# A change to a kernel

A Trainium2 kernel in raw Bass. Each change is traced through the code before it is run; then its result is given, and at the end why.

## The inputs

From the reference program:

~~~python
kernel_name = 'mk_adaln_d1_jaxref_r4_f00bca'
_drawn_inputs = setup_inputs
def setup_inputs(seed: int=0):
    np.random.seed(seed)
    _w = jnp.asarray
    def _L0_attn_setup():
        import jax, jax.numpy as jnp
        import numpy as np
        EPS = 1e-08
        def _combine(c1, c2):
            a1, b1 = c1
            a2, b2 = c2
            return (a1 * a2, a2 * b1 + b2)
        key = jax.random.key(seed)
        ks = jax.random.split(key, 5)
        B, S, D = (4, 512, 256)
        H = 2 * D
        x = jax.random.normal(ks[0], (B, S, D), dtype=jnp.float32)
        rms_scale = jnp.ones((D,), dtype=jnp.float32)
        split_scale = jax.random.uniform(ks[1], (D,), dtype=jnp.float32)
        W_K = jax.random.normal(ks[2], (D, H), dtype=jnp.float32) * D ** (-0.5)
        W_ugg = jax.random.normal(ks[3], (D, 3 * H), dtype=jnp.float32) * D ** (-0.5)
        W_out = jax.random.normal(ks[4], (H, D), dtype=jnp.float32) * H ** (-0.5)
        return {'x': x, 'rms_scale': rms_scale, 'split_scale': split_scale, 'W_K': W_K, 'W_ugg': W_ugg, 'W_out': W_out}
    _L0_attn_in = _L0_attn_setup()
    def _L0_ffn_setup():
        import jax, jax.numpy as jnp
        import numpy as np
        N_EMBED = 256
        FFN_HIDDEN = 1024
        NUM_EXPERTS = 8
        TOP_K = 2
        key = jax.random.key(seed)
        ks = jax.random.split(key, 8)
        d, f, E = (N_EMBED, FFN_HIDDEN, NUM_EXPERTS)
        s_d = 1.0 / np.sqrt(d)
        s_f = 1.0 / np.sqrt(f)
        return {'x': jax.random.normal(ks[0], (2, 512, d), dtype=jnp.float32), 'Wg': jax.random.uniform(ks[1], (d, E), jnp.float32, -s_d, s_d), 'bg': jax.random.uniform(ks[2], (E,), jnp.float32, -s_d, s_d), 'W1': jax.random.uniform(ks[3], (E, d, f), jnp.float32, -s_d, s_d), 'b1': jax.random.uniform(ks[4], (E, f), jnp.float32, -s_d, s_d), 'W2': jax.random.uniform(ks[5], (E, f, d), jnp.float32, -s_f, s_f), 'b2': jax.random.uniform(ks[6], (E, d), jnp.float32, -s_f, s_f)}
    _L0_ffn_in = _L0_ffn_setup()
    _L0_c = _w((lambda *s: np.random.randn(*s).astype(np.float32) * 0.05)(4, 256))
    _L0_wmod = _w((lambda *s: np.random.randn(*s).astype(np.float32) * 0.05)(256, 6 * 256) * 256 ** (-0.5))
    _d = {'L0_attn_x': _L0_attn_in['x'], 'L0_attn_rms_scale': _L0_attn_in['rms_scale'], 'L0_attn_split_scale': _L0_attn_in['split_scale'], 'L0_attn_W_K': _L0_attn_in['W_K'], 'L0_attn_W_ugg': _L0_attn_in['W_ugg'], 'L0_attn_W_out': _L0_attn_in['W_out'], 'L0_ffn_Wg': _L0_ffn_in['Wg'], 'L0_ffn_bg': _L0_ffn_in['bg'], 'L0_ffn_W1': _L0_ffn_in['W1'], 'L0_ffn_b1': _L0_ffn_in['b1'], 'L0_ffn_W2': _L0_ffn_in['W2'], 'L0_ffn_b2': _L0_ffn_in['b2'], 'L0_c': _L0_c, 'L0_wmod': _L0_wmod}
    _x0 = _d['L0_attn_x']
    _d['L0_attn_x'] = jax.random.normal(jax.random.fold_in(jax.random.key(seed), 1), (4, 1024, 256), dtype=_x0.dtype)
    del _x0
    return _d
def setup_inputs(seed=0):
    import zlib
    import numpy as np
    out = dict(_drawn_inputs(seed))
    spreads = {'L0_attn_rms_scale': (1.0, 0.6)}
    factors = {'L0_attn_split_scale': 4.433,
     'L0_attn_W_K': 8.0,
     'L0_ffn_bg': 8.0,
     'L0_ffn_b1': 25.42,
     'L0_ffn_b2': 8.0}
    for name, (base, spread) in spreads.items():
        noise = np.random.default_rng([zlib.crc32(name.encode()), seed]).standard_normal(out[name].shape)
        drawn = base * np.exp(spread * noise) if base else spread * noise
        out[name] = jnp.asarray(drawn.astype(out[name].dtype))
    for name, factor in factors.items():
        out[name] = (out[name] * factor).astype(out[name].dtype)
    return out
~~~

## The kernel

This version passes the check below. Parts that the changes do not touch are left out, as marked.

~~~python
from contextlib import ExitStack
import concourse.bass as bass
from concourse import mybir
F32 = mybir.dt.float32
F32R = mybir.dt.float32r
BF16 = mybir.dt.bfloat16
I32 = mybir.dt.int32
ALU = mybir.AluOpType
ACT = mybir.ActivationFunctionType
AX = mybir.AxisListType.X
D = 256
H = 512
E = 8
# ... lines 14 to 18 left out
DW = D + MW
NG = 8
NB = 4
TOK = NG * T
CAP = TOK
MAGIC = 0x5F3759DF
KINDS = (("k_ready", 0), ("in_gated", 2), ("scanned", 1), ("o_gated", 3))
# ... lines 26 to 32 stand in the diff
    "hx_ready", "main_done", "in_gated", "k_ready", "out_gated", "u_gated", "w_ready", "scanned",
    "o_gated", "projected", "x2_ready", "x2_stored0", "x2_stored1",
    "x2_summed", "x2_mean", "x2_squared", "x2_stats", "x2_scaled", "x2_scaled_last", "h2_ready", "h2_ready_last", "h2_turned", "h2t_copied", "logits_done",
    "chosen", "ranked", "ranks_read", "places_ready", "sent0", "sent1", "sent2", "counted", "late_ready",
    "total_counted", "counts_ready", "gate_diff", "gate_sigmoid", "weights_ready", "pad_places", "pads_sent0",
    "pads_sent1", "few_ready", "pads_done", "meta_made", "meta_copied", "gb_loaded", "tick_pool", "tick_sp",
    "raw_loaded0", "raw_loaded1", "split_high1", "split_high2", "split_low1", "split_low2", "rows_loaded",
    "rows_turned", "rows_high", "rows_low", "layer1_done", "gelu_done", "hidden_low", "layer2_done", "y_taken",
    "y_ready", "y_sent0", "y_sent1", "dve_a", "dve_b", "dve_c", "act_own", "pool_own",
)
def build(nc, x, rms, split, W_K, W_ugg, W_out, Wg, bg, W1, b1, W2, b2, c, wmod, out):
# ... lines 44 to 50 left out
    with ExitStack() as ctx:
        def sb(stack, name, shape, dt=F32):
            return stack.enter_context(nc.sbuf_tensor(name, shape, dt))
        h2all = sb(ctx, "h2all", [128, 4 * NG, DW])
# ... lines 55 to 57 left out
        ident = sb(ctx, "ident", [128, 128])
        upper = sb(ctx, "upper", [128, 128], BF16)
        ones = sb(ctx, "ones", [128, 128], BF16)
        zcol = sb(ctx, "zcol", [128, 1])
# ... lines 62 to 69 left out
        iof = sb(ctx, "iof", [128, 210])
# ... lines 71 to 84 left out
        selb = sb(ctx, "selb", [128, 4, E], BF16)
        csum = sb(ctx, "csum", [128, E], BF16)
# ... lines 87 to 93 left out
        nf = sb(ctx, "nf", [128, 2, E])
        few = sb(ctx, "few", [128, 1], I32)
        gl = sb(ctx, "gl", [128, 1])
        lateint = sb(ctx, "lateint", [1, 1], I32)
        ncmp = sb(ctx, "ncmp", [128, 2, E, 14])
# ... lines 99 to 104 stand in the diff
        yb = [ctx.enter_context(nc.psum_tensor(f"yb{i}", [128, 512], F32)) for i in range(2)]
        with ExitStack() as p1:
            WH = sb(p1, "WH", [128, 2, 2048], F32R)
# ... lines 108 to 146 left out
        b2b = x2f.rearrange("p (e d) -> p e d", e=E)
# ... lines 148 to 156 left out
        thr = iof[:, 64:176].rearrange("p (e m) -> p e m", e=E)
# ... lines 158 to 161 left out
        S = {name: ctx.enter_context(nc.semaphore("s_" + name)) for name in SEMAPHORES}
        own = {"dve_a": 0, "dve_b": 0, "dve_c": 0, "act_own": 0, "pool_own": 0}
        def past(e, name, n):
            if n > 0:
                e.wait_ge(S[name], n)
        def bc(ap, j):
            return ap.unsqueeze(1).to_broadcast([128, j, ap.shape[-1]])
        def link(e, ins, name):
            own[name] += 1
            ins.then_inc(S[name], 1)
            e.wait_ge(S[name], own[name])
        def lk(e, ins, name):
            own[name] += 1
            n = own[name]
            ins.then_inc(S[name], 1)
            yield
            e.wait_ge(S[name], n)
        def weave(*chains):
            live = list(chains)
            while live:
                for chain in list(live):
                    if next(chain, "done") == "done":
                        live.remove(chain)
        def mod(b, n):
            return mb[:, b % 3, n * D:(n + 1) * D]
# ... lines 187 to 201 left out
        def split_low(e, n, q):
            r = slice(q * 512, (q + 1) * 512)
            e.wait_ge(S["split_high1" if q < 4 else "split_high2"], 4 * n + q % 4 + 1)
            e.tensor_tensor(SL[n % 2][:, r], wraw[n % 2][:, r], SH[n % 2][:, r].bitcast(F32), ALU.subtract)\
                .then_inc(S["split_low1" if q < 5 else "split_low2"], 1)
        def split_done(e, n):
            e.wait_ge(S["split_low1"], 5 * (n + 1))
            e.wait_ge(S["split_low2"], 3 * (n + 1))
        def counts_of(e):
            rs = [e.alloc_register(f"counts{h}") for h in range(2)]
            for h in range(2):
                e.reg_load(rs[h], kpk[0:1, h:h + 1])
            return rs
# ... lines 215 to 244 left out
        def sp_program(e):
# ... lines 246 to 254 left out
            e.dma_start(vrow[0:64, :], b1.rearrange("e (f p) -> (e f) p", p=128)).then_inc(S["vec_loaded"], 16)
            e.dma_start(vrow[64:66, :], rms.rearrange("(c p) -> c p", p=128)).then_inc(S["vec_loaded"], 16)
            e.dma_start(vrow[66:68, :], split.rearrange("(c p) -> c p", p=128)).then_inc(S["vec_loaded"], 16)
            e.dma_start(vrow[68:76, :], c.rearrange("b (c p) -> (b c) p", p=128)).then_inc(S["vec_loaded"], 16)
# ... lines 259 to 265 left out
            e.dma_start(wg[:, :, :], Wg.rearrange("(c p) n -> p c n", p=128)).then_inc(S["gate_loaded"], 16)
            e.dma_start(bgb[:, :], bg.partition_broadcast(128)).then_inc(S["gate_loaded"], 16)
# ... lines 268 to 272 left out
            e.dma_start(mb[:, 0, 2 * D:6 * D], modd[0, 2 * D:6 * D].partition_broadcast(128))\
                .then_inc(S["mod_loaded0"], 16)
            for b in range(1, 3):
                e.dma_start(mb[:, b, :], modd[b, :].partition_broadcast(128)).then_inc(S[f"mod_loaded{b}"], 16)
# ... lines 277 to 282 left out
            def store_x2(g):
                e.wait_ge(S["x2_ready"], g + 1)
                e.dma_start(rows(out_rows, g), x2b[:, g % 2, :, :]).then_inc(S[f"x2_stored{g % 2}"], 16)
            for g in range(NG):
                if g == 3:
                    e.wait_ge(S["h2_ready"], 2)
                    e.dma_start(mb[:, 0, :], modd[3, :].partition_broadcast(128)).then_inc(S["mod_loaded0"], 16)
                if g + 3 < NG:
                    e.wait_ge(S["hx_ready"], g + 1)
# ... lines 292 to 307 stand in the diff
                due("rows_turned", 2)
                due("meta_copied", 1)
# ... lines 310 to 318 left out
            with e.If_ne(r_late, 0):
                e.wait_ge(S["sent2"], 16 * 8 * 2)
                e.wait_ge(S["counts_ready"], 1)
# ... lines 322 to 324 left out
            for n in range(E):
# ... lines 326 to 333 left out
                    e.reg_add(r_pos, r_pos, 128)
                    return Xd[bass.ds(e.snap(r_at, min_val=0, max_val=E * CAP - 128), 128), :]
# ... lines 336 to 341 stand in the diff
                        split_done(e, n)
                        load_w1(n + 2)
                if n == 0:
# ... lines 345 to 350 stand in the diff
                if n + 2 < E:
                    load_w2(n + 2)
            load(lambda j: Xd[0:128, :])
        def pool_program(e):
            e.memset(ident[:, :], 0.0).then_inc(S["const_made"], 1)
            e.memset(upper[:, :], 1.0).then_inc(S["const_made"], 1)
            e.memset(ones[:, :], 1.0).then_inc(S["const_made"], 1)
            e.memset(zcol[:, :], 0.0).then_inc(S["const_made"], 1)
            e.wait_ge(S["const_made"], 4)
            e.affine_select(out=ident[:, :], in_=ident[:, :], compare_op=ALU.not_equal, fill=1.0, base=0,
                            pattern=[[-1, 128]], channel_multiplier=1).then_inc(S["const_made"], 1)
            e.affine_select(out=upper[:, :], in_=upper[:, :], compare_op=ALU.is_gt, fill=0.0, base=0,
                            pattern=[[1, 128]], channel_multiplier=-1).then_inc(S["const_made"], 1)
            e.memset(csum[:, :], 0.0).then_inc(S["const_made"], 1)
            e.memset(zfill, 0.0).then_inc(S["zero_made"], 1)
            e.iota(ioi[:, 0:32].rearrange("p (j e) -> p j e", j=4), [[0, 4], [1, E]], base=-8,
                   channel_multiplier=0).then_inc(S["iota_made"], 1)
            e.iota(ioi[:, 32:64].rearrange("p (j e) -> p j e", j=4), [[0, 4], [CAP, E]], base=0,
                   channel_multiplier=0).then_inc(S["iota_made"], 1)
            e.iota(ioi[:, 64:176].rearrange("p (e m) -> p e m", e=E), [[0, E], [TE, 14]], base=2 * TE,
                   channel_multiplier=0).then_inc(S["iota_made"], 1)
            e.iota(ioi[:, 176:178], [[128, 2]], base=-127, channel_multiplier=1).then_inc(S["iota_made"], 1)
            e.iota(ioi[:, 180:196].rearrange("p (j e) -> p j e", j=2), [[128, 2], [256, E]], base=E * CAP,
                   channel_multiplier=1).then_inc(S["iota_made"], 1)
            for i in range(E // 2):
                e.memset(p32[:, :, i], float(32 ** i)).then_inc(S["iota_made"], 1)
            e.iota(ioi[:, 178:180], [[128, 2]], base=0, channel_multiplier=0).then_inc(S["iota_made"], 1)
# ... lines 378 to 382 left out
            e.wait_ge(S["vec_copied"], 1)
            e.tensor_tensor(sv[:, :], vT[:, 64:66], vT[:, 66:68], ALU.mult).then_inc(S["scale_made"], 1)
            e.wait_ge(S["c_sigmoid"], 1)
            e.tensor_tensor(scT[:, :, :].rearrange("p c b -> p b c"), vT[:, 68:76].rearrange("p (b c) -> p b c", b=NB),
                            sgc[:, :].rearrange("p (b c) -> p b c", b=NB), ALU.mult).then_inc(S["c_silu"], 1)
            e.wait_ge(S["iota_made"], 6 + E // 2)
            e.tensor_copy(iof[:, 0:196], ioi[:, 0:196]).then_inc(S["iota_made"], 1)
            def token_columns():
                e.wait_ge(S["mod_made"], 5)
                e.wait_ge(S["pads_zeroed"], 16 * E)
                e.memset(h2all[:, :, D + 6:D + 8], 0.0).then_inc(S["meta_made"], 1)
# ... lines 394 to 397 left out
            def ln1_modulate(g):
# ... lines 399 to 406 left out
                e.tensor_tensor(hg, hg, bc(mod(b, 0), 4), ALU.add).then_inc(S["h_ready"], 1)
# ... lines 408 to 421 left out
            def ln2_modulate(g):
                b = g // 2
                e.wait_ge(S["x2_scaled"], g + 1)
                hv = h2all[:, 4 * g:4 * g + 4, 0:D]
                link(e, e.tensor_tensor(hv, hv, bc(mod(b, 4), 4), ALU.mult), "pool_own")
                e.tensor_tensor(hv, hv, bc(mod(b, 3), 4), ALU.add).then_inc(S["h2_ready"], 1)
            def send(g, half):
# ... lines 429 to 433 left out
                for j in range(4 * g + 2 * half, 4 * g + 2 * half + 2):
                    for p in (pos[:, 0, :], pos[:, 1, :]):
                        e.indirect_dma_start(out=Xd, out_offset=bass.IndirectOffsetOnAxis(ap=p[:, j:j + 1], axis=0),
                                             in_=h2all[:, j, :], in_offset=None).then_inc(S[name], 16)
            for g in range(NG):
# ... lines 439 to 455 left out
                    pads_put(e, 0)
                if g >= 2:
# ... lines 458 to 465 stand in the diff
            send(g, 1)
            rl, due = counter(e, "pool", ("y_ready", "meta_copied", "y_sent0", "y_sent1", "gb_loaded"))
            e.wait_ge(S["counts_ready"], 2)
            ks = counts_of(e)
# ... lines 470 to 479 left out
            e.wait_ge(S["x2_stored0"], 16 * (NG // 2))
            e.wait_ge(S["x2_stored1"], 16 * (NG // 2))
# ... lines 482 to 484 left out
            e.wait_ge(S["few_ready"], 1)
            r_few = e.alloc_register("pool_few")
            e.reg_load(r_few, few[0:1, 0:1])
# ... lines 488 to 492 left out
            for n in range(E):
                def tile(first, parts):
                    if first and n + 1 < E:
# ... lines 496 to 515 left out
        def act_program(e):
# ... lines 517 to 538 left out
            def ln1_xn(g):
                e.wait_ge(S["rms_ready"], g + 1)
                past(e, "xn_turned", 2 * g)
# ... lines 542 to 544 left out
            def xn_high(g):
                for k in range(2):
                    e.wait_ge(S["xn_turned"], 2 * g + k + 1)
                    past(e, "main_done", 16 * (g - 1))
                    e.activation(xh[:, g % 2, k, :], tp[k][:, :], ACT.Copy).then_inc(S["xn_high"], 1)
            def gates_in(g, hc):
                n = 4 * g + hc
                past(e, "scanned", n - 3)
                past(e, "k_ready", n - 3)
                link(e, e.activation(kb[:, hc, 0:1], kb[:, hc, T:T + 1] if g % 2 else zcol[:, :], ACT.Copy), "act_own")
# ... lines 555 to 557 left out
                past(e, "u_gated", n - 1)
# ... lines 559 to 563 left out
            def ln2_square(g):
                e.wait_ge(S["x2_mean"], g + 1)
                e.wait_ge(S["x2_ready"], g + 1)
                past(e, "x2_squared", g)
                for j in range(4):
                    i = e.activation(sqk[:, j, :], x2b[:, g % 2, j, :], ACT.Square, bias=sm2[:, 1, j:j + 1],
                                     accum_out=sm2[:, 2, j:j + 1])
                i.then_inc(S["x2_squared"], 1)
# ... lines 572 to 578 stand in the diff
            def h2t_copy(g):
                past(e, "logits_done", g)
                for k in range(2):
                    e.wait_ge(S["h2_turned"], 2 * g + k + 1)
                    e.activation(h2T[:, k, :], tp[k][:, :], ACT.Copy).then_inc(S["h2t_copied"], 1)
            def gate_sigmoid(g):
                e.wait_ge(S["gate_diff"], g + 1)
                past(e, "weights_ready", g)
                e.activation(sgw[:, :, :], exw[:, :, :], ACT.Sigmoid).then_inc(S["gate_sigmoid"], 1)
            e.wait_ge(S["const_made"], 4)
            e.activation(gl[:, :], zcol[:, :], ACT.Sigmoid)
            e.wait_ge(S["vec_turned"], 1)
            e.activation(vT[:, :], tp[0][:, 0:76], ACT.Copy).then_inc(S["vec_copied"], 1)
            e.wait_ge(S["vec_copied"], 1)
            e.activation(sgc[:, :], vT[:, 68:76], ACT.Sigmoid).then_inc(S["c_sigmoid"], 1)
# ... lines 594 to 604 left out
            for g in range(NG):
# ... lines 606 to 628 left out
                else:
                    ln2_scale(g - 1)
# ... lines 631 to 636 left out
            g = NG - 1
            h2t_copy(g - 1)
# ... lines 639 to 647 stand in the diff
                    due("rows_turned", 1)
                    e.activation(fh[:, k, :], tp[k][:, 0:TE], ACT.Copy).then_inc(S["rows_high"], 1)
# ... lines 650 to 658 stand in the diff
                    c_ = slice(0, 128 * parts)
                    for f in range(NF):
# ... lines 661 to 664 left out
                        e.activation(h32[:, f % 2, c_], mm[f % 4][:, c_], ACT.Gelu_apprx_tanh, bias=bias)
                        e.activation(hh[:, f, c_], mm[f % 4][:, c_], ACT.Gelu_apprx_tanh, bias=bias)\
                            .then_inc(S["gelu_done"], 1)
# ... lines 668 to 673 stand in the diff
                n = 4 * g + hc
                e.wait_ge(S["xn_low"], 2 * g + 2)
# ... lines 676 to 679 left out
                for q in range(2 * part, 2 * part + 2):
                    emptied, kind = KINDS[q]
                    past(e, emptied, n)
# ... lines 683 to 691 left out
            def turn_xn(g):
                e.wait_ge(S["xn_ready"], g + 1)
                e.wait_ge(S["vec_copied"], 1)
                past(e, "xn_low", 2 * g)
                past(e, "ranks_read", g - 2)
                for k in range(2):
                    for j in range(4):
                        i = e.transpose(tp[k][:, j * 128:(j + 1) * 128], xnb[:, j, k * 128:(k + 1) * 128], ident[:, :])
                    i.then_inc(S["xn_turned"], 1)
            def project(g, hc):
# ... lines 702 to 704 left out
                if hc == 0:
                    past(e, "x2_ready", g)
                for j in range(4):
                    i = e.matmul(yb[j // 2][:, (j % 2) * D:(j % 2 + 1) * D], og[:, n % 2, j * 128:(j + 1) * 128],
                                 wog[:, (g // 2) % 2, hc, :], start=(hc == 0 and j % 2 == 0), stop=(hc == 3),
                                 skip_group_check=True)
# ... lines 711 to 721 stand in the diff
            def logits(g):
                e.wait_ge(S["h2t_copied"], 2 * g + 2)
                e.wait_ge(S["gate_loaded"], 32)
# ... lines 725 to 732 left out
                i.then_inc(S["logits_done"], 1)
            def rank(g):
                e.wait_ge(S["chosen"], g + 1)
                past(e, "counted", g)
                e.wait_ge(S["const_made"], 7)
                flat = selb[:, :, :].rearrange("p j e -> p (j e)")
                if g >= NG - 2:
                    e.wait_ge(S["in_gated"], 4 * NG)
                    e.wait_ge(S["ranks_read"], g)
                o = at_places(g)
                e.matmul(o, upper[:, :], flat, start=True, stop=False, skip_group_check=True)
                for q in range(1, 4):
                    e.matmul(o[:, E * q:4 * E], ones[:, :], flat[:, 0:E * (4 - q)], start=False, stop=False,
                             skip_group_check=True)
                e.matmul(o, ones[:, :], bc(csum[:, :], 4), start=False, stop=True,
                         skip_group_check=True).then_inc(S["ranked"], 1)
            e.wait_ge(S["const_made"], 6)
            e.wait_ge(S["vec_loaded"], 64)
            e.transpose(tp[0][:, 0:76], vrow[:, :], ident[0:76, 0:76]).then_inc(S["vec_turned"], 1)
# ... lines 752 to 766 left out
            for g in range(NG):
# ... lines 768 to 778 left out
                if g >= 2:
                    rank(g - 2)
# ... lines 781 to 787 left out
                    turn_h2(g - 1)
                project(g, 2)
# ... lines 790 to 801 stand in the diff
                for k in range(2):
                    for j in range(2):
                        i = e.transpose(tp[k][:, j * 128:(j + 1) * 128], xin[:, j, k * 128:(k + 1) * 128], ident[:, :])
# ... lines 805 to 808 left out
            ks = []
            for n in range(E):
# ... lines 811 to 817 stand in the diff
                        for t, (a, b) in enumerate(((w1h, fh), (w1h, fl), (w1l, fh))):
                            i = e.matmul(mm[f % 4][:, 0:TE], a[:, k, f * 128:(f + 1) * 128], b[:, k, :],
                                         start=(k == 0 and t == 0), stop=(k == 1 and t == 2))
                    i.then_inc(S["layer1_done"], 1)
                def layer2(f, parts):
# ... lines 823 to 825 left out
                    for j in range(parts):
                        for t, (a, b) in enumerate(((hh, w2h), (hh, w2l), (hl, w2h))):
                            i = e.matmul(yb[0][:, j * D:(j + 1) * D], a[:, f, j * 128:(j + 1) * 128], b[:, f, :],
                                         start=(f == 0 and j == 0 and t == 0), stop=(f == NF - 1 and t == 2),
                                         skip_group_check=True)
                    i.then_inc(S["layer2_done"], 1)
                def tile(first, parts):
# ... lines 833 to 838 stand in the diff
                    if first and n == 0:
                        e.wait_ge(S["counts_ready"], 2)
                        ks.extend(counts_of(e))
# ... lines 842 to 844 left out
                tiles(e, ks, n, tile)
        def dve_program(e):
            def rsqrt(v, y, a):
                yield from lk(e, e.tensor_scalar(a.bitcast(I32), v.bitcast(I32), 1, None, ALU.logical_shift_right), "dve_a")
                yield from lk(e, e.tensor_scalar(y.bitcast(I32), a.bitcast(I32), -1, MAGIC, ALU.mult, ALU.add), "dve_a")
                for _ in range(3):
                    yield from lk(e, e.tensor_tensor(a, y, y, ALU.mult), "dve_a")
                    yield from lk(e, e.scalar_tensor_tensor(a, a, -0.5, v, ALU.mult, ALU.mult), "dve_a")
                    yield from lk(e, e.scalar_tensor_tensor(y, a, 1.5, y, ALU.add, ALU.mult), "dve_a")
            def moments(src, q, y, free, free_n, ready):
                for j in range(4):
                    i = e.bn_stats(bst[:, q, j, :], src[:, j, :])
                yield from lk(e, i, "dve_a")
                for j in range(4):
                    i = e.bn_aggr(mv[:, q, j, :], bst[:, q, j, :])
                yield from lk(e, i, "dve_a")
                v, a = nt[:, 2 * q, :], nt[:, 2 * q + 1, :]
                yield from lk(e, e.tensor_scalar(v, mv[:, q, :, 1], 1e-5, None, ALU.add), "dve_a")
                past(e, free, free_n)
# ... lines 864 to 872 left out
                yield from lk(e, e.tensor_scalar(v, ss[:, g % 2, :], 1.0 / D, 1e-34, ALU.mult, ALU.max), "dve_a")
                yield from rsqrt(v, y, a)
                yield from lk(e, e.tensor_tensor(d, v, y, ALU.mult), "dve_a")
                yield from lk(e, e.tensor_scalar(d, d, 1e-8, None, ALU.add), "dve_a")
# ... lines 877 to 918 left out
                    link(e, e.tensor_copy(cy[:, hc:hc + 1], ob[:, T - 1:T]), "dve_a")
            def add_y(g):
# ... lines 921 to 925 left out
                if g < NG - 1:
# ... lines 927 to 931 left out
                    i.then_inc(S["x2_ready"], 1)
                    e.wait_ge(S["x2_ready"], g + 1)
# ... lines 934 to 938 left out
                i.then_inc(S["x2_ready"], 1)
            def ln2_stats(g):
                e.wait_ge(S["x2_ready"], g + 1)
                if g < NG - 1:
                    y = rsn2[:, g % 2, :, :]
                    v, a = nt[:, 2, :], nt[:, 3, :]
                    e.wait_ge(S["x2_squared"], g + 1)
                    yield from lk(e, e.tensor_scalar(v, sm2[:, 2, :], 1.0 / D, 1e-5, ALU.mult, ALU.add), "dve_a")
                    past(e, "x2_scaled", g - 1)
                    yield from rsqrt(v, y[:, 0, :], a)
                    e.tensor_tensor(y[:, 1, :], sm2[:, 1, :], y[:, 0, :], ALU.mult).then_inc(S["x2_stats"], 1)
                    return
                yield from moments(x2b[:, g % 2, :, :], 1, rsn2[:, g % 2, :, :], "x2_scaled", g - 1, "x2_stats")
            def top2(g):
                e.wait_ge(S["logits_done"], g + 1)
                m1, m2 = mx1[:, :], mx2[:, :]
                sel1, sel2 = (sel[:, q, :, :] for q in range(2))
                def wide(v):
                    return v.unsqueeze(2).to_broadcast([128, 4, E])
                def first(src, mx, to):
                    yield from lk(e, e.tensor_tensor(rt[:, 0, :, :], src, wide(mx), ALU.is_equal), "dve_b")
                    yield from lk(e, e.tensor_tensor(rt[:, 0, :, :], rt[:, 0, :, :], em8, ALU.mult), "dve_b")
                    yield from lk(e, e.tensor_reduce(rmin[:, :], rt[:, 0, :, :], AX, ALU.min), "dve_b")
                    yield from lk(e, e.tensor_tensor(to, em8, wide(rmin[:, :]), ALU.is_equal), "dve_b")
                yield from lk(e, e.tensor_tensor(Lg[:, :, :], at_logits(g).rearrange("p (j e) -> p j e", j=4),
                                                 bc(bgb[:, :], 4), ALU.add), "dve_b")
                yield from lk(e, e.tensor_reduce(m1, Lg[:, :, :], AX, ALU.max), "dve_b")
                yield from first(Lg[:, :, :], m1, sel1)
                yield from lk(e, e.scalar_tensor_tensor(rt[:, 1, :, :], sel1, -3e38, Lg[:, :, :], ALU.mult, ALU.add), "dve_b")
                yield from lk(e, e.tensor_reduce(m2, rt[:, 1, :, :], AX, ALU.max), "dve_b")
                yield from first(rt[:, 1, :, :], m2, sel2)
                e.tensor_tensor(selb[:, :, :], sel1, sel2, ALU.add).then_inc(S["chosen"], 1)
                yield
                past(e, "weights_ready", g)
                e.tensor_tensor(exw[:, :, 0:E], Lg[:, :, :], wide(m1), ALU.subtract)
                yield
                e.tensor_tensor(exw[:, :, E], m2, m1, ALU.subtract).then_inc(S["gate_diff"], 1)
            def gate_weights(g):
                hm = h2all[:, 4 * g:4 * g + 4, :]
                e.wait_ge(S["gate_sigmoid"], g + 1)
                yield from lk(e, e.tensor_scalar(exw[:, :, :], sgw[:, :, :], -1.0, 1.0, ALU.mult, ALU.add), "dve_c")
                yield from lk(e, e.reciprocal(exw[:, :, :], exw[:, :, :]), "dve_c")
                yield from lk(e, e.tensor_tensor(exw[:, :, :], sgw[:, :, :], exw[:, :, :], ALU.mult), "dve_c")
                yield from lk(e, e.tensor_reduce(wsum[:, 0, :], exw[:, :, 0:E], AX, ALU.add), "dve_c")
                yield from lk(e, e.scalar_tensor_tensor(wsum[:, 1, :], wsum[:, 0, :], 1e-8, exw[:, :, E],
                                                        ALU.mult, ALU.add), "dve_c")
                yield from lk(e, e.tensor_scalar(wsum[:, 1, :], wsum[:, 1, :], 1.0, None, ALU.add), "dve_c")
                yield from lk(e, e.reciprocal(hm[:, :, D], wsum[:, 1, :]), "dve_c")
                e.tensor_tensor(hm[:, :, D + 1], exw[:, :, E], hm[:, :, D], ALU.mult).then_inc(S["weights_ready"], 1)
            def place(g):
                e.wait_ge(S["ranked"], g + 1)
                sel1, sel2 = (sel[:, q, :, :] for q in range(2))
                e.tensor_tensor(rt[:, 2, :, :], at_places(g).rearrange("p (j e) -> p j e", j=4), ebase, ALU.add)\
                    .then_inc(S["ranks_read"], 1)
                yield
                e.wait_ge(S["ranks_read"], g + 1)
                if g == NG - 2:
                    e.tensor_scalar(lateint[0:1, 0:1], rt[0:1, 2, 0, 0:1], float(TE), None, ALU.is_lt)\
                        .then_inc(S["late_ready"], 1)
                    yield
                yield from lk(e, e.tensor_tensor(rt[:, 3, :, :], rt[:, 2, :, :], sel1, ALU.mult), "dve_b")
                hm = h2all[:, 4 * g:4 * g + 4, :]
                e.wait_ge(S["meta_made"], 7)
                yield from lk(e, e.tensor_reduce(hm[:, :, D + 2], rt[:, 3, :, :], AX, ALU.add), "dve_b")
                yield from lk(e, e.tensor_tensor(rt[:, 3, :, :], rt[:, 2, :, :], sel2, ALU.mult), "dve_b")
# ... lines 1004 to 1009 stand in the diff
            def pads_go(n0, n1):
                t, x_, v = (prex[:, q, :, n0:n1] for q in range(1, 4))
                dmp = dump[:, :, n0:n1]
                link(e, e.tensor_tensor(t, x_, dmp, ALU.subtract), "dve_a")
                link(e, e.tensor_tensor(t, t, v, ALU.mult), "dve_a")
                link(e, e.tensor_tensor(t, t, dmp, ALU.add), "dve_a")
                e.tensor_scalar(prei[:, :, n0:n1], t, float(DW // MW), float(D // MW), ALU.mult, ALU.add)\
                    .then_inc(S["pad_places"], 1)
            def pads():
                x_, v = prex[:, 2, :, :], prex[:, 3, :, :]
                link(e, e.tensor_tensor(x_, rt[:, 2, 0:2, :], tq.unsqueeze(2).to_broadcast([128, 2, E]), ALU.subtract),
                     "dve_a")
                link(e, e.tensor_tensor(v, x_, ebase[:, 0:2, :], ALU.is_ge), "dve_a")
                link(e, e.scalar_tensor_tensor(v, selb[:, 0:2, :], 0.5, v, ALU.is_lt, ALU.mult), "dve_a")
                pads_go(0, 1)
            def pads_where():
                a, x_, v = (prex[:, q, :, :] for q in (0, 2, 3))
                link(e, e.tensor_tensor(a, ebase[:, 0:2, :], bc(nf[:, 0, :], 2), ALU.add), "dve_a")
                link(e, e.tensor_tensor(a, x_, a, ALU.is_ge), "dve_a")
                link(e, e.tensor_tensor(v, v, a, ALU.mult), "dve_a")
# ... lines 1030 to 1047 stand in the diff
            e.wait_ge(S["mod_made"], 2)
            e.tensor_copy(mb[:, 0, 0:D], yb[0][:, 0:D]).then_inc(S["mod0_copied"], 1)
            e.wait_ge(S["mod0_copied"], 2)
            e.wait_ge(S["x_scaled"], 1)
            link(e, e.tensor_tensor(hb[:, 0, :, :], hb[:, 0, :, :], bc(mod(0, 1), 4), ALU.mult), "dve_a")
            e.tensor_tensor(hb[:, 0, :, :], hb[:, 0, :, :], bc(mod(0, 0), 4), ALU.add).then_inc(S["h_ready"], 1)
            weights_low(0, 0)
            weights_low(0, 1)
            weave(ln1_norm(0))
# ... lines 1057 to 1059 left out
            for g in range(NG):
                if g == 0:
                    mod_guards()
                    weave(ln1_stats(1))
                elif g + 2 < NG:
                    weave(ln1_stats(g + 2), ln1_norm(g + 1))
                elif g + 1 < NG:
                    weave(ln1_norm(g + 1))
# ... lines 1068 to 1070 left out
                if g >= 2:
                    weave(top2(g - 2))
                recur(g, 1)
                if g == 0:
                    weave(ln1_norm(1), ln1_stats(2))
                weave(*([ln2_stats(g - 1)] if g >= 1 else []), *([place(g - 2), gate_weights(g - 2)] if g >= 2 else []))
                if g == 2:
                    pads()
                recur(g, 2)
                if g + 1 < NG:
                    xn_low(g + 1)
# ... lines 1082 to 1106 stand in the diff
            e.reg_mov(rl["dve_c"], own["dve_c"])
            def mark(ins):
                ins.then_inc(S["dve_c"], 1)
            def part():
                for k in range(2):
                    due("rows_high", 1)
                    e.tensor_tensor(fl[:, k, :], tp[k][:, 0:TE], fh[:, k, :].bitcast(F32), ALU.subtract)\
# ... lines 1114 to 1117 left out
            e.sem_inc(S["hidden_low"], 2)
            e.sem_inc(S["y_taken"], 1)
            e.reg_mov(rl["y_taken"], 1)
# ... lines 1121 to 1129 stand in the diff
                    small = {
                        1: lambda: e.tensor_tensor(a, at, nom[:, :].unsqueeze(2).to_broadcast([128, 2, 2]), ALU.is_ge),
                        2: lambda: e.scalar_tensor_tensor(b, at, float((n + 1) * CAP), a, ALU.is_lt, ALU.mult),
                        3: lambda: e.tensor_tensor(c_, b, xm[:, :, 0:2], ALU.mult),
                        4: lambda: e.tensor_reduce(wB[:, :], c_, AX, ALU.add),
# ... lines 1135 to 1137 left out
                    if first:
                        mark(e.tensor_scalar(nom[:, :], nom0, float(n * CAP), None, ALU.add))
                        due("dve_c", 1)
                    for f in range(NF):
# ... lines 1142 to 1149 left out
                        if first and n == 0 and f == 4:
                            ks.extend(counts_of(e))
                        if first and n == 0 and f == NF - 1:
                            pads_where()
                        if first and n + 1 < E:
                            if f < 4:
                                split_high(e, n + 1, f)
                            if f in (2, 3, 5, 6):
                                split_low(e, n + 1, (2, 3, 5, 6).index(f))
                    if first and n + 1 < E:
# ... lines 1160 to 1165 left out
                    e.tensor_tensor(ytmp[:, 0:parts, :], yb[0][:, 0:parts * D].rearrange("p (j d) -> p j d", j=parts),
                                    bc(b2b[:, n, :], parts), ALU.add).then_inc(S["y_taken"], 1)
# ... lines 1168 to 1210 left out
~~~

## The check

Each version is built for the chip and then run in the instruction-level simulator with its race detector on. The run must end, and the outputs must be finite and agree with the reference within bounds. A version can fail by a data race, a semaphore race, a deadlock, NaN or inf, wrong values, a read of memory that it has not written, or a refusal by the build. The simulator fills memory that was never written with NaN and refuses most reads of bytes that still belong to an earlier tile. The race detector takes semaphore waits and drains, with what follows from them, as order. Queue order serves between TensorE's matmuls and transposes, except in the row-tile case below; on another engine it does not order a compute instruction's write after an earlier compute instruction's read, whatever the distance. It also counts as data races, when nothing orders them, two engines on one PSUM bank and 32-partition quadrant, reads included; two matmuls from different row tiles of one tiling mode into one bank and quadrant; and two Pool instructions in which different Q7 cores both read or both write the same 16 partitions, the cores being counted from each operand's start partition. A wait on an engine's compute instruction covers its earlier compute instructions. Most reads of SBUF or PSUM bytes last written under another tensor's name are refused, padding included.

## Change 1, to the kernel above

~~~diff
--- before.py
+++ after.py
@@ -26,7 +26,7 @@
 X_LOADED = ("x_loaded0", "x_loaded1", "x_loaded2")
 SEMAPHORES = (
     "x_loaded0", "x_loaded1", "x_loaded2", "wk_loaded", "wugg_loaded", "wout_loaded", "wmod_loaded", "wmod2_loaded",
-    "vec_loaded", "gate_loaded", "b2_loaded", "const_made", "iota_made", "vec_turned", "vec_copied", "c_sigmoid",
+    "vec_loaded", "gate_loaded", "b2_loaded0", "b2_loaded1", "const_made", "iota_made", "vec_turned", "vec_copied", "c_sigmoid",
     "c_silu", "scale_made", "mod_made", "mod0_copied", "mod_copied", "mod_guarded", "mod_written", "mod_loaded0",
     "mod_loaded1", "mod_loaded2", "zero_made", "pads_zeroed", "w_high", "w_low", "wout_gated", "b1_copied",
     "x_stats", "x_scaled", "h_ready", "h_squared", "rms_ready", "xn_ready", "xn_turned", "xn_high", "xn_low",
@@ -99,6 +99,7 @@
         kf2 = sb(ctx, "kf2", [128, 2, E])
         kpk = sb(ctx, "kpk", [128, 2], I32)
         kf = sb(ctx, "kf", [128, E])
+        kf3 = sb(ctx, "kf3", [128, 4])
         nmint = sb(ctx, "nmint", [128, E], I32)
         tp = [ctx.enter_context(nc.psum_tensor(f"tp{i}", [128, 512], F32)) for i in range(2)]
         mm = [ctx.enter_context(nc.psum_tensor(f"mm{i}", [128, 512], F32)) for i in range(4)]
@@ -292,16 +293,13 @@
                     e.dma_start(xb[:, g % 3, :, :], rows(x_rows, g + 3)).then_inc(S[X_LOADED[g % 3]], 16)
                 if g >= 1:
                     store_x2(g - 1)
-            store_x2(NG - 1)
             e.wait_ge(S["sent0"], 16 * 8 * 4)
             load_w1(1)
             load_w2(1)
-            e.wait_ge(S["x2_scaled"], NG - 1)
-            e.wait_ge(S["x2_scaled_last"], 1)
-            e.wait_ge(S["x2_stored0"], 16 * (NG // 2))
-            e.wait_ge(S["x2_stored1"], 16 * (NG // 2))
-            e.dma_start(b2b[:, :, :].rearrange("p e d -> p (e d)"),
-                        b2.rearrange("e d -> (e d)").partition_broadcast(128)).then_inc(S["b2_loaded"], 16)
+            store_x2(NG - 1)
+            def load_b2(n0, n1):
+                e.dma_start(b2b[:, n0:n1, :].rearrange("p e d -> p (e d)"),
+                            b2[n0:n1, :].rearrange("e d -> (e d)").partition_broadcast(128)).then_inc(S["b2_loaded1" if n0 else "b2_loaded0"], 16)
             r_pos, r_at, r_last = (e.alloc_register("sp_" + k) for k in ("pos", "at", "last"))
             rl, due = counter(e, "sp", ("rows_turned", "meta_copied"))
             def load(rows_of):
@@ -336,6 +334,11 @@
                 def tile(first, parts):
                     load(rows_of)
                     if first and n == 0:
+                        e.wait_ge(S["x2_scaled"], NG)
+                        e.wait_ge(S["x2_scaled_last"], 1)
+                        e.wait_ge(S["x2_stored0"], 16 * (NG // 2))
+                        e.wait_ge(S["x2_stored1"], 16 * (NG // 2))
+                        load_b2(0, 1)
                         e.wait_ge(S["counts_ready"], 2)
                         e.reg_load(r_last, nmint[0:1, n:n + 1])
                     if first and n + 2 < E:
@@ -345,6 +348,7 @@
                     tile(True, 2)
                     ks = counts_of(e)
                     e.wait_ge(S["sent2"], 16 * 8 * 2)
+                    load_b2(1, E)
                     more_tiles(e, ks, n, tile)
                 else:
                     tiles(e, ks, n, tile)
@@ -458,8 +462,6 @@
                     send(g - 2, 0)
             g = NG - 1
             send(g - 2, 1)
-            for q in range(5, 8):
-                split_low(e, 0, q)
             send(g - 1, 0)
             send(g - 1, 1)
             send(g, 0)
@@ -572,7 +574,7 @@
             def ln2_scale(g):
                 e.wait_ge(S["x2_stats"], g + 1)
                 e.wait_ge(S["pads_zeroed"], 16 * E)
-                for j in range(4):
+                for j in range(4) if g < NG - 1 else range(2, 4):
                     scale, bias = (rsn2[:, g % 2, q, j:j + 1] for q in range(2))
                     i = e.activation(h2all[:, 4 * g + j, 0:D], x2b[:, g % 2, j, :], ACT.Identity, scale=scale, bias=bias)
                 i.then_inc(S["x2_scaled"], 1)
@@ -639,9 +641,9 @@
             for q in range(8):
                 split_high(e, 0, q)
             gate_sigmoid(g - 1)
+            ln2_scale(g)
             h2t_copy(g)
             gate_sigmoid(g)
-            e.activation(gl[:, :], zcol[:, :], ACT.Gelu_apprx_tanh)
             rl, due = counter(e, "act", ("layer1_done", "hidden_low", "layer2_done", "rows_turned"))
             def part():
                 for k in range(2):
@@ -650,9 +652,10 @@
             e.reg_mov(rl["rows_turned"], 2)
             e.sem_inc(S["gelu_done"], 4)
             part()
-            e.wait_ge(S["counts_ready"], 2)
+            e.activation(gl[:, :], zcol[:, :], ACT.Gelu_apprx_tanh)
+            e.wait_ge(S["logits_done"], NG)
             e.activation(b1T[:, :], vT[:, 0:64], ACT.Copy).then_inc(S["b1_copied"], 1)
-            ks = counts_of(e)
+            ks = []
             e.wait_ge(S["b1_copied"], 1)
             for n in range(E):
                 def tile(first, parts):
@@ -668,6 +671,9 @@
                         if first and n + 1 < E and f >= 4:
                             split_high(e, n + 1, f)
                     part()
+                    if first and n == 0:
+                        e.wait_ge(S["counts_ready"], 2)
+                        ks.extend(counts_of(e))
                 tiles(e, ks, n, tile)
         def pe_program(e):
             def main_part(g, hc, part):
@@ -711,11 +717,17 @@
                 i.then_inc(S["projected"], 1)
             def turn_h2(g):
                 e.wait_ge(S["h2_ready"], min(g + 1, NG - 1))
-                past(e, "h2_ready_last", g - NG + 2)
                 e.wait_ge(S["xn_low"], 2 * min(g + 3, NG))
                 past(e, "ranks_read", min(g, NG - 2))
+                if g == NG - 1:
+                    e.wait_ge(S["h2_ready_last"], 1)
+                    for k in range(2):
+                        for j in range(2):
+                            e.transpose(tp[k][:, j * 128:(j + 1) * 128],
+                                        h2all[:, 4 * g + j, k * 128:(k + 1) * 128], ident[:, :])
+                    e.wait_ge(S["h2_ready_last"], 2)
                 for k in range(2):
-                    for j in range(4):
+                    for j in range(2 if g == NG - 1 else 0, 4):
                         i = e.transpose(tp[k][:, j * 128:(j + 1) * 128],
                                         h2all[:, 4 * g + j, k * 128:(k + 1) * 128], ident[:, :])
                     i.then_inc(S["h2_turned"], 1)
@@ -790,12 +802,14 @@
             g = NG - 1
             project(g, 3)
             logits(g - 1)
+            rank(g - 1)
             turn_h2(g)
-            rank(g - 1)
             logits(g)
             rank(g)
-            e.wait_ge(S["counted"], NG)
-            e.matmul(yb[1][:, 0:E], ones[:, :], csum[:, :], start=True, stop=True).then_inc(S["total_counted"], 1)
+            e.wait_ge(S["x2_ready"], NG)
+            for j in range(4):
+                e.matmul(yb[1][:, 0:E], ones[:, :], selb[:, j, :], start=(j == 0), stop=False)
+            e.matmul(yb[1][:, 0:E], ones[:, :], csum[:, :], start=False, stop=True).then_inc(S["total_counted"], 1)
             rl, due = counter(e, "pe", ("gelu_done", "hidden_low", "y_taken", "rows_loaded", "rows_low"))
             def turn():
                 due("rows_loaded", 32)
@@ -811,7 +825,11 @@
                 s = n % 2
                 w1h, w1l = (t[s][:, 0:2048].rearrange("p (c n) -> p c n", c=2) for t in (SH, SL))
                 w2h, w2l = (t[s][:, 2048:4096].rearrange("p (c n) -> p c n", c=NF) for t in (SH, SL))
-                split_done(e, n)
+                if n == 0:
+                    e.wait_ge(S["split_low1"], 5)
+                    e.wait_ge(S["ranks_read"], NG)
+                else:
+                    split_done(e, n)
                 def layer1(f, parts):
                     due("gelu_done", 1)
                     for k in range(2):
@@ -833,6 +851,8 @@
                     due("rows_low", 2)
                     for f in range(NF):
                         layer1(f, parts)
+                        if first and n == 0 and f == 4:
+                            e.wait_ge(S["split_low2"], 3)
                         if f >= 4:
                             layer2(f - 4, parts)
                     layer2(NF - 4, parts)
@@ -1004,6 +1024,8 @@
                 yield from lk(e, e.tensor_reduce(hm[:, :, D + 3], rt[:, 3, :, :], AX, ALU.add), "dve_b")
                 e.tensor_copy(pos[:, :, 4 * g:4 * g + 4], hm[:, :, D + 2:D + 4].rearrange("p j q -> p q j"))\
                     .then_inc(S["places_ready"], 1)
+                if g == NG - 1:
+                    return
                 past(e, "counted", g)
                 yield from lk(e, e.tensor_reduce(kf[:, :], selb[:, :, :].rearrange("p j e -> p e j"), AX, ALU.add), "dve_b")
                 e.tensor_tensor(csum[:, :], csum[:, :], kf[:, :], ALU.add).then_inc(S["counted"], 1)
@@ -1030,18 +1052,19 @@
                 pads_go(1, E)
             def counts():
                 e.wait_ge(S["total_counted"], 1)
-                link(e, e.tensor_copy(nf[:, 0, :], yb[1][:, 0:E]), "dve_a")
-                link(e, e.tensor_scalar(nf[:, 1, :], nf[:, 0, :], -128.0, None, ALU.add), "dve_a")
+                yield from lk(e, e.tensor_copy(nf[:, 0, :], yb[1][:, 0:E]), "dve_a")
+                yield from lk(e, e.tensor_scalar(nf[:, 1, :], nf[:, 0, :], -128.0, None, ALU.add), "dve_a")
                 e.tensor_scalar(nmint[:, :], nf[:, 1, :], 0.0, None, ALU.max).then_inc(S["counts_ready"], 1)
-                link(e, e.tensor_tensor(ncmp[:, :, :, :], nf[:, :, :].unsqueeze(3).to_broadcast([128, 2, E, 14]),
-                                        thr.unsqueeze(1).to_broadcast([128, 2, E, 14]), ALU.is_gt), "dve_a")
-                link(e, e.tensor_reduce(kf2[:, :, :], ncmp[:, :, :, :], AX, ALU.add), "dve_a")
-                link(e, e.scalar_tensor_tensor(kf2[:, 0, :], kf2[:, 0, :], 2.0, kf2[:, 1, :], ALU.add, ALU.add), "dve_a")
-                link(e, e.tensor_tensor(kf2[:, 0, :], kf2[:, 0, :], iof[:, 196:204], ALU.mult), "dve_a")
-                link(e, e.tensor_reduce(kf[:, 0:2], kf2[:, 0, :].rearrange("p (h i) -> p h i", h=2), AX, ALU.add), "dve_a")
-                e.tensor_copy(kpk[:, :], kf[:, 0:2]).then_inc(S["counts_ready"], 1)
-                link(e, e.tensor_reduce(kf[:, 2:3], nf[:, 1, :], AX, ALU.min), "dve_a")
-                e.tensor_scalar(few[:, :], kf[:, 2:3], 0.0, None, ALU.is_lt).then_inc(S["few_ready"], 1)
+                yield from lk(e, e.tensor_tensor(ncmp[:, :, :, :], nf[:, :, :].unsqueeze(3).to_broadcast([128, 2, E, 14]),
+                                                 thr.unsqueeze(1).to_broadcast([128, 2, E, 14]), ALU.is_gt), "dve_a")
+                yield from lk(e, e.tensor_reduce(kf2[:, :, :], ncmp[:, :, :, :], AX, ALU.add), "dve_a")
+                yield from lk(e, e.scalar_tensor_tensor(kf2[:, 0, :], kf2[:, 0, :], 2.0, kf2[:, 1, :], ALU.add, ALU.add), "dve_a")
+                yield from lk(e, e.tensor_tensor(kf2[:, 0, :], kf2[:, 0, :], iof[:, 196:204], ALU.mult), "dve_a")
+                yield from lk(e, e.tensor_reduce(kf3[:, 0:2], kf2[:, 0, :].rearrange("p (h i) -> p h i", h=2), AX, ALU.add), "dve_a")
+                e.tensor_copy(kpk[:, :], kf3[:, 0:2]).then_inc(S["counts_ready"], 1)
+                yield
+                yield from lk(e, e.tensor_reduce(kf3[:, 2:3], nf[:, 1, :], AX, ALU.min), "dve_a")
+                e.tensor_scalar(few[:, :], kf3[:, 2:3], 0.0, None, ALU.is_lt).then_inc(S["few_ready"], 1)
             weave(ln1_stats(0))
             e.wait_ge(S["mod_made"], 1)
             e.tensor_scalar(mb[:, 0, D:2 * D], mm[3][:, 0:D], 1.0, None, ALU.add).then_inc(S["mod0_copied"], 1)
@@ -1082,25 +1105,24 @@
                 recur(g, 3)
             g = NG - 1
             add_y(g)
-            weave(ln2_stats(g))
+            weave(ln2_stats(g), top2(g - 1))
             e.wait_ge(S["x2_stats"], NG)
-            for j in range(4):
+            for j in range(2):
                 i = e.tensor_scalar(h2all[:, 4 * g + j, 0:D], x2b[:, g % 2, j, :], rsn2[:, g % 2, 0, j:j + 1],
                                     rsn2[:, g % 2, 1, j:j + 1], ALU.mult, ALU.add)
             i.then_inc(S["x2_scaled_last"], 1)
             e.wait_ge(S["x2_scaled_last"], 1)
-            hv = h2all[:, 4 * g:4 * g + 4, 0:D]
-            link(e, e.tensor_tensor(hv, hv, bc(mod(g // 2, 4), 4), ALU.mult), "dve_a")
-            e.tensor_tensor(hv, hv, bc(mod(g // 2, 3), 4), ALU.add).then_inc(S["h2_ready_last"], 1)
-            weave(top2(g - 1))
+            for j in range(0, 4, 2):
+                if j:
+                    e.wait_ge(S["x2_scaled"], NG)
+                hv = h2all[:, 4 * g + j:4 * g + j + 2, 0:D]
+                link(e, e.tensor_tensor(hv, hv, bc(mod(g // 2, 4), 2), ALU.mult), "dve_a")
+                e.tensor_tensor(hv, hv, bc(mod(g // 2, 3), 2), ALU.add).then_inc(S["h2_ready_last"], 1)
             weave(place(g - 1), gate_weights(g - 1))
-            for q in range(0, 2):
+            for q in range(5):
                 split_low(e, 0, q)
             weave(top2(g))
-            weave(place(g), gate_weights(g))
-            for q in range(2, 5):
-                split_low(e, 0, q)
-            counts()
+            weave(place(g), gate_weights(g), counts())
             rl, due = counter(e, "dve", ("gelu_done", "rows_high", "layer2_done", "y_taken", "y_sent0", "y_sent1", "rows_loaded", "gb_loaded", "dve_c"))
             e.reg_mov(rl["gelu_done"], 4)
             e.reg_mov(rl["layer2_done"], NF)
@@ -1121,9 +1143,11 @@
             ks = []
             part()
             columns()
+            for q in range(5, 8):
+                split_low(e, 0, q)
             for n in range(E):
-                if n == 0:
-                    e.wait_ge(S["b2_loaded"], 16)
+                if n < 2:
+                    e.wait_ge(S["b2_loaded1" if n else "b2_loaded0"], 16)
                 def tile(first, parts):
                     a, b, c_ = (wsl[:, q, :, :] for q in range(3))
                     at = xm[:, :, 2:4]
~~~

### Trace

1. The hunks, in diff order:
- `b2_loaded` becomes `b2_loaded0` and `b2_loaded1`.
- `kf3` [128,4] is added.
- SP: `load_w1(1)` and `load_w2(1)` go ahead of `store_x2(NG - 1)`. The bias load is split into `load_b2(0, 1)` and `load_b2(1, E)`.
- Pool: loses `split_low(e, 0, 5..7)`.
- ACT: `ln2_scale(7)` runs on j=2,3. The Gelu warm-up moves. `b1T` waits on `logits_done`. `ks` is filled inside the tile.
- PE: `turn_h2(7)` goes in halves. `rank(6)` precedes it. The total is taken from `selb` plus `csum` in `yb[1]`. The waits on the low halves for n=0 are split.
- DVE: `place(7)` stops early, `counts` becomes a generator, the last group is halved, `top2(6)` moves up, and the low splits move.

2. Bias overlay. `b2b` is a view of `x2f`, 8×256 fp32 columns. `x2b` has 2×4×256, so, read as the same bytes, experts 0–3 are slot 0 and experts 4–7 are slot 1. Do both loads come after the last readers? `load_b2(0, 1)` stands after `x2_scaled` 8, `x2_scaled_last` 1 and both stores at 64. `x2_scaled` 8 is ACT's last read of slot 1. `x2_scaled_last` covers DVE's rows 0,1, and earlier DVE work such as `bn_stats`. The stores cover the DMA reads. `load_b2(1, E)` follows on the same program. DVE waits `b2_loaded0` before n=0 and `b2_loaded1` before n=1. Each semaphore has one DMA of 16, so no partial count is shared. Closed.

3. Can SP block? The n=0 tile loads rows, then waits for ACT's `ln2_scale(7)` and DVE's `x2_scaled_last`. Both belong to the phase-one tail and neither needs `b2_loaded0`. `load_b2(1, E)` waits for `sent2` 256. Pool's sends need `places_ready` and the weights, not expert work. No cycle.

4. Halved last group. DVE runs `weave(ln2_stats(7), top2(6))`, the first on `dve_a` and the second on `dve_b`, so each own-counter stays with one chain. `top2(6)` needs `logits_done` 7, which PE gives by `logits(6)` before it waits for anything of group 7. ACT's `gate_sigmoid(6)` needs `gate_diff` 7 from that weave; `ln2_scale(7)` then needs `x2_stats` 8, also from it. DVE scales rows 28,29 of `h2all` and ACT rows 30,31. DVE's second trip waits `x2_scaled` 8 before it touches rows 30,31. `h2_ready_last` reaches 1, then 2. PE waits 1 for the j=0,1 transposes and 2 for j=2,3. The two j=2,3 loops each increment `h2_turned` once per k, giving the usual two per group. Does PE write `tp` under ACT's read of group 6? `logits(6)` waited `h2t_copied` 14. Closed.

5. Moved `rank(6)`. It waits `chosen` 7, from `top2(6)`, now earlier on DVE. `counted` 6 and `ranks_read` 6 come from `place(5)`. DVE's next block needs only `x2_scaled` from ACT, and ACT needs DVE only up to `gate_diff` 7. PE reaches `turn_h2(7)` without needing `place(6)`. `rank(7)` waits `ranks_read` 7, which `place(6)` supplies. No cycle.

6. Total. `place(6)` leaves `csum` with groups 0–6, and `rank(7)` waits `counted` 7. `place(7)` returns before adding group 7. PE instead adds `ones` × `selb[:, j, :]` for four j, then `ones` × `csum`: the same total. `selb` for group 7 is covered by `chosen` 8 in `rank(7)`. Flags: start is true for j=0 only, so the Trainium skill's rule that the first matmul clears the bits and later ones accumulate gives one group over the same columns. Is `yb[1]` free? `x2_ready` 8 follows `add_y(7)`. `counted` now ends at 7, and the printed waits ask for no 8.

7. Woven `counts`. `place` uses `dve_b`, `gate_weights` `dve_c`, `counts` `dve_a`. DVE's wait for `total_counted` comes after `place(7)` issued `ranks_read` 8 and after `gate_weights` passed `gate_sigmoid` 8. PE needs `chosen` 8 and `counted` 7 for it, both earlier on DVE. ACT's `gate_sigmoid(7)` needs `h2t_copy(7)` and `gate_diff` 8, not `counts`. Data: `nf`, `ncmp`, `kf2` and `kf3` are each written under `lk` before being read. `kf3[:, 0:2]` and `[:, 2:3]` are disjoint and written before use. Column 3 is never read. `counts_ready` is 1 after `nmint` and 2 after `kpk`.

8. Low splits for n=0. DVE does q=0..4, giving `split_low1` 5, and q=5..7 after `part()` and `columns()`, giving `split_low2` 3. w1 is columns 0:2048, q=0..3; w2 is q=4..7. PE asks for `split_low1` 5 before layer 1 and `split_low2` 3 after `layer1(4)`, before `layer2(0)`. DVE's `part()` needs rows turned and ACT's `fh`, both before layer 1, so PE's wait can be met. What `columns()` waits for is left out.

9. Could another increment meet `split_low2` ≥ 3? If Pool makes expert 1's q=5..7, it needs `split_high2` 6 or more. ACT issues `split_high(e, n + 1, f)` for f=5 only after the gelu of f=5, hence after `layer1(5)`, which PE issues after the wait for 3. The first three are DVE's. SP's `split_done(e, 0)` meets the same first increments.

10. Do layer 1's PSUM writes pass a reader? `at_places(7)` is read by the `rt[:, 2]` add. PE waits `ranks_read` 8, which also covers `top2(7)`'s logits read, earlier on DVE. `tp` was read by `h2t_copy(7)`, waited in `logits(7)`.

11. ACT's `ks` is empty at the call and extended inside the first tile after `counts_ready` 2, the pattern PE and DVE already show. `b1T` is written after `logits_done` 8. Its placement is left out, so an overlay cannot be judged.

12. Early weight loads. `load_w1(1)` formerly came after SP saw `x2_ready` 8; now SP has seen 7, plus `sent0` 512. Does `wraw[1]` share bytes with something phase one still reads? Its allocation and the body of `load_w1` are left out. No printed line shows a conflict, so this stays as residual risk. The row load is safer: SP still waits `x2_ready` 8 in `store_x2(7)` first.

13. Weighing. No printed line yields a certain fault: counts agree, chains have separate counters, and the waits form no cycle. The riskiest visible access is the bias DMA over `x2b`, closed by `e.wait_ge(S["x2_scaled"], NG)` together with the `x2_scaled_last` and `x2_stored` waits. The leftover danger is a data race on the early `wraw[1]` load or on `b1T`. The forecast is a pass.

Verdict before the run: it passes the check (chance of passing: 73 in 100).

### Result

The version passed the check. It also gave the right result on a Trainium2 chip.

## Why change 1 passed

A near version failed with a semaphore race:

~~~text
SemaphoreRace: SP (I-172) increments semaphore 110:s_b2_loaded from 16 to 32 and is not ordered after DVE (I-11679)'s wait for it >= 16, which can be met by SP (I-163) (incremented it to 16) and also by this update: on hardware the wait may pass after either.
~~~

From that version to this one:

~~~diff
--- before.py
+++ after.py
@@ -27,5 +27,5 @@
 SEMAPHORES = (
     "x_loaded0", "x_loaded1", "x_loaded2", "wk_loaded", "wugg_loaded", "wout_loaded", "wmod_loaded", "wmod2_loaded",
-    "vec_loaded", "gate_loaded", "b2_loaded", "const_made", "iota_made", "vec_turned", "vec_copied", "c_sigmoid",
+    "vec_loaded", "gate_loaded", "b2_loaded0", "b2_loaded1", "const_made", "iota_made", "vec_turned", "vec_copied", "c_sigmoid",
     "c_silu", "scale_made", "mod_made", "mod0_copied", "mod_copied", "mod_guarded", "mod_written", "mod_loaded0",
     "mod_loaded1", "mod_loaded2", "zero_made", "pads_zeroed", "w_high", "w_low", "wout_gated", "b1_copied",
@@ -300,5 +300,5 @@
             def load_b2(n0, n1):
                 e.dma_start(b2b[:, n0:n1, :].rearrange("p e d -> p (e d)"),
-                            b2[n0:n1, :].rearrange("e d -> (e d)").partition_broadcast(128)).then_inc(S["b2_loaded"], 16)
+                            b2[n0:n1, :].rearrange("e d -> (e d)").partition_broadcast(128)).then_inc(S["b2_loaded1" if n0 else "b2_loaded0"], 16)
             r_pos, r_at, r_last = (e.alloc_register("sp_" + k) for k in ("pos", "at", "last"))
             rl, due = counter(e, "sp", ("rows_turned", "meta_copied"))
@@ -1148,5 +1148,5 @@
             for n in range(E):
                 if n < 2:
-                    e.wait_ge(S["b2_loaded"], 16 * (n + 1))
+                    e.wait_ge(S["b2_loaded1" if n else "b2_loaded0"], 16)
                 def tile(first, parts):
                     a, b, c_ = (wsl[:, q, :, :] for q in range(3))
~~~

The change loads the expert biases with two DMAs that SP issues one after the other. `load_b2(0, 1)` comes in the first tile of n=0, and `load_b2(1, E)` comes after `e.wait_ge(S["sent2"], 16 * 8 * 2)`. DVE has to know which of the two has landed.

The line that keeps this right is `.then_inc(S["b2_loaded1" if n0 else "b2_loaded0"], 16)`, with DVE's `e.wait_ge(S["b2_loaded1" if n else "b2_loaded0"], 16)`. Each semaphore then has a single DMA, and 16 can mean only that one.

The near version put both on `b2_loaded`, with `16 * (n + 1)` on DVE. The message names that case: SP (I-172) takes the count from 16 to 32 and is not ordered after DVE's wait for 16, which SP (I-163) or this update can meet. Nothing in SP's printed lines between the two loads waits for the first load to have landed or for DVE to have passed its bias wait.

The deciding rule is stated by the message. The Trainium skill's page on DMA supports it: engines post their increments separately, and with two DMAs in flight on one semaphore the later one can fill the earlier one's count. The other visible risk, bias over `x2b`, is closed by the `x2_scaled`, `x2_scaled_last` and store waits.

The trace in hindsight. The forecast was right. Step 2 decided it: "Each semaphore has one DMA of 16, so no partial count is shared" is the difference from the near version. Step 13 ranked the bias DMA's overlay of `x2b` as the riskiest access, although step 2 already held the semaphore point.

One clause of step 4 is false: PE does not give `logits(6)` "before it waits for anything of group 7". `project(g, 3)` with g = 7 stands before `logits(g - 1)` and reads group 7's `og`. The conclusion stands, because DVE issues `top2(6)` only after `recur(7, 3)` and `add_y(7)`, so group 7's projection does not wait for it. Recounted: stores 16 × 4 = 64 each, `sent2` 16 × 8 × 2 = 256, `sent0` 16 × 8 × 4 = 512, `split_low1` 5 and `split_low2` 3.

Steps 8, 11 and 12 left `columns()`, the placement of `b1T` and `load_w1` open, on left-out lines. The pass settles these for the simulator. The chip run gave the right result, which shows no harm there in that run.

To carry over. When one DMA load is split into two that may be in flight together and the consumer waits for the first part alone, check that each part has its own semaphore, or that the second is issued only after the first has landed or the consumer has passed its wait for the first.
